# A change to a kernel

A Trainium2 kernel in raw Bass. Each change is traced through the code before it is run; then its result is given, and at the end why.

## The inputs

The reference program's inputs, by name, type and shape:

~~~text
x: float32 [32, 64, 256]
ctx_2048: float32 [32, 64, 256]
L0_xattn_Wh: float32 [2, 128, 128]
L0_xattn_wg_w: float32 [256, 256]
L0_xattn_wo_w: float32 [256, 256]
L0_xattn_gn_gamma: float32 [256]
L0_xattn_gn_beta: float32 [256]
L0_ffn_gate_w: float32 [16, 256]
L0_ffn_w_gate: float32 [16, 176, 256]
L0_ffn_w_up: float32 [16, 176, 256]
L0_ffn_w_down: float32 [16, 256, 176]
L1_ffn_gate_w: float32 [16, 256]
L1_ffn_expert_up_w: float32 [16, 352, 256]
L1_ffn_expert_down_w: float32 [16, 256, 176]
L1_ffn_shared_up_w: float32 [704, 256]
L1_ffn_shared_down_w: float32 [256, 352]
~~~

## The kernel

This version passes the check below. Parts that the changes do not touch are left out, as marked.

~~~python
from contextlib import ExitStack
import numpy as np
import concourse.bass as bass
from concourse import mybir
F32 = mybir.dt.float32
F32R = mybir.dt.float32r
BF16 = mybir.dt.bfloat16
I32 = mybir.dt.int32
U32 = mybir.dt.uint32
ALU = mybir.AluOpType
ACT = mybir.ActivationFunctionType
AX = mybir.AxisListType.X
P = 128
B, S, D = 32, 64, 256
TOK = B * S
NT = TOK // P
DK = D // P
BLK = 512
NBLK = TOK // BLK
TPB = BLK // P
E = 16
HID = 176
SHARED = 352
EXPERT_SLABS = E * HID // P
# ... lines 25 to 33 left out
HPH = HEADS // DK
VW = 2 * (HD + 1)
WCOLS = 3 * DK * P
# ... lines 37 to 39 left out
PREP_FROM = 7
ROUTE_FROM = 7
HALF_HID = HID // 2
WEXP = DK * 2 * HID + 2 * D
REGION = TOK + P
DUMMY = E * REGION
ROW = D + 2 * E
NOWHERE = TOK
TILES = ((TOK - BLK) * TOPK[0] + E * (P - 1)) // P, (TOK * TOPK[1] + E * (P - 1)) // P
FIRST = 0, TILES[0]
XG, YS, META = 4, 4, 16
# ... lines 51 to 53 left out
def retention_mixture_layers(nc, x_d, ctxT_d, keys_d, vals_d, wh_d, wg_d, wo_d, gamma_d, beta_d, router_d,
# ... lines 55 to 59 left out
    with ExitStack() as ctx:
        def sb(name, shape, dt=F32):
            return ctx.enter_context(nc.sbuf_tensor(name, shape, dt))
        def sem(name):
            return ctx.enter_context(nc.semaphore(name))
# ... lines 65 to 70 left out
        offset = sb("offset", [P, 3, NT])
# ... lines 72 to 74 left out
        x_hi_at = nc.sbuf_base
        x_hi = sb("x_hi", [P, 2, DK, BLK], F32R)
        x_lo = sb("x_lo", [P, 2, DK, BLK], F32R)
        arena_at = nc.sbuf_base
        late = E * WEXP + 2 * WCOLS
        arena = sb("arena", [P, late + NT * ROW])
        big = arena[:, 0:4 * TOK]
        experts = arena[:, 0:E * WEXP]
        xT = big[:, 0:DK * TOK].rearrange("p (k n) -> p k n", k=DK)
        qT = big[:, DK * TOK:2 * DK * TOK].rearrange("p (k n) -> p k n", k=DK)
        ctxT = arena[:, 2 * DK * TOK:3 * DK * TOK].rearrange("p (k n) -> p k n", k=DK)
        val_buf = arena[:, 3 * DK * TOK:late]
        row_buf = arena[:, late:late + NT * ROW].rearrange("p (t n) -> p t n", t=NT)
        key_width = 2 * DK * HPH * S
        vals = arena[:, 2 * key_width:2 * key_width + B * PAIRS * VW].rearrange("p (b i w) -> p b i w", b=B, i=PAIRS)
        ring_at = 2 * key_width + B * PAIRS * VW
        sums = arena[:, ring_at:ring_at + RING * (SUMS - 1) * D].rearrange("p (u n d) -> p u n d", u=RING, n=SUMS - 1)
        last_sums = arena[:, 0:2 * NT * D].rearrange("p (n t d) -> p n t d", n=2, t=NT)
        w2 = nc.alloc_sbuf_tensor_at("w2", [P, 2, WCOLS], F32R, offset=arena_at + 4 * E * WEXP)
        kT = val_buf[:, 0:DK * TOK].rearrange("p (k n) -> p k n", k=DK)
        work = sb("work", [P, 8 * BLK])
        def pair_of(at, width):
            return work[:, at:at + 2 * width].rearrange("p (s n) -> p s n", s=2)
# ... lines 98 to 104 left out
        counts, tiles_of, tiles_upto, before, held = (table(E) for _ in range(5))
# ... lines 106 to 151 left out
        weights_at = nc.sbuf_base
        weights = sb("weights", [P, 2, E // HALF, BLK])
        x_third = nc.alloc_sbuf_tensor_at("x_third", [P, 2, DK, BLK], F32R, offset=weights_at)
# ... lines 155 to 161 left out
        place_idx = sb("place_idx", [P, NT, 8], U32)
        meta = sb("meta", [P, META, 2])
        zeros = sb("zeros", [P, P], BF16)
# ... lines 165 to 170 stand in the diff
        h_lo = sb("h_lo", [P, 2, BLK], F32R)
        raw = w_raw[:].rearrange("p s n -> p (s n)")
        xg = raw[:, 0:XG * D].rearrange("p (s n) -> p s n", s=XG)
# ... lines 174 to 179 stand in the diff
        bank = [psum[:, i, :] for i in range(8)]
        prep_bank = bank[5]
        def xn_of(ln, t):
            if ln == 3 or ln == 1 and t >= TPB:
                return row_buf[:, t, 0:D]
# ... lines 185 to 195 stand in the diff
            slot = j % 3
            if slot == 2:
                return x_third[:, 0], x_third[:, 1]
            return x_hi[:, slot], x_lo[:, slot]
# ... lines 200 to 208 left out
            return prep_bank[:, 0:D]
        def logits_at(ln, j):
            at = prep_bank if ln == 1 else bank[1] if j < NBLK - 1 else bank[4]
# ... lines 212 to 218 stand in the diff
            sem(n) for n in ("ident_in", "consts_in", "wh_in", "attw_in"))
        vals_in = [sem(f"vals_in{b}") for b in range(2)]
# ... lines 221 to 227 stand in the diff
            proj_done, x_added = (sem(n) for n in (
                "v_done", "v_evac", "g_done", "g_relu", "gates_ready", "o_done", "gn_var", "gn_ready", "wy_ready",
                "wyT_done", "wyT_evac", "proj_done", "x_added"))
        router_split, logits_done, z_ready, ez_ready, cwp_ready, cwT_done, cwT_evac, weights_done, weights_ready = (
            sem(n) for n in ("router_split", "logits_done", "z_ready", "ez_ready", "cwp_ready", "cwT_done", "cwT_evac",
                             "weights_done", "weights_ready"))
        w_in = [sem(f"w_in{j}") for j in range(RAW)]
        up_hi, down_hi, up_split, down_split, gate_done, up_done, down_done = (
            sem(n) for n in ("up_hi", "down_hi", "up_split", "down_split", "gate_done", "up_done", "down_done"))
        first_up_split, first_down_split = sem("first_up_split"), sem("first_down_split")
        silu_ready, sgc_ready, h_ready, h_hi_ready, h_lo_ready, y_added, yn_ready = (
            sem(n) for n in ("silu_ready", "sgc_ready", "h_ready", "h_hi_ready", "h_lo_ready", "y_added", "yn_ready"))
        keys_in = [sem(f"keys_in{j}") for j in range(3)]
        s_done, s_evac, smax_ready, shifted, probs_ready, pT_done, \
            pT_evac, pv_done, att_added = (sem(n) for n in (
                "s_done", "s_evac", "smax_ready", "shifted",
                "probs_ready", "pT_done", "pT_evac", "pv_done", "att_added"))
        dve_chain, pool_chain, out_done = sem("dve_chain"), sem("pool_chain"), sem("out_done")
        slab_in, slab_hi, slab_split, pad_in, pads_out, experts_in = (
            sem(n) for n in ("slab_in", "slab_hi", "slab_split", "pad_in", "pads_out", "experts_in"))
        mask_ready, place_done, idx_ready, counts_done, lines_ready, lines_done, ids_ready = (
            sem(n) for n in ("mask_ready", "place_done", "idx_ready", "counts_done", "lines_ready", "lines_done",
                             "ids_ready"))
        att_norm, pads_ready, last_done, last_evac = (
            sem(n) for n in ("att_norm", "pads_ready", "last_done", "last_evac"))
        rows_out = [sem(f"rows_out{j}") for j in range(NBLK)]
        sums_set, summed = sem("sums_set"), sem("summed")
        sums_in = [sem(f"sums_in{u}") for u in range(RING // 2)]
        xg_in = [sem(f"xg_in{j}") for j in range(XG)]
        ys_out = [sem(f"ys_out{j}") for j in range(YS)]
        last_clear = sem("last_clear")
        last_in = [sem(f"last_in{b}") for b in range(NBLK)]
        xt_done, xt_evac, eup_done, esilu_ready, eh_ready, eht_done, eht_evac, ey_done, ey_evac, combined = (
            sem(n) for n in ("xt_done", "xt_evac", "eup_done", "esilu_ready", "eh_ready", "eht_done", "eht_evac",
                             "ey_done", "ey_evac", "combined"))
        STEPS = EXPERT_SLABS
        SHARED_STEPS = [(k // SHARED_SLABS, k % SHARED_SLABS, STEPS + k) for k in range(NBLK * SHARED_SLABS)]
        ALL_STEPS = STEPS + NBLK * SHARED_SLABS
# ... lines 266 to 277 stand in the diff
        block = ctx.enter_context(nc.Block())
        @block.sync
        def _(sp):
            sp.dma_start(ident[:], identf_d).then_inc(ident_in, 16)
            for j in range(NBLK):
# ... lines 283 to 286 left out
                cols = slice(BLK * j, BLK * (j + 1))
                sp.dma_start(ctxT[:, :, cols], ctxT_d[:, :, cols]).then_inc(ctx_in[j], 16)
# ... lines 289 to 300 left out
            def zero_rows(sum_d, first, tiles, done):
                src = pad_d[:, 0:D].unsqueeze(1).broadcast_to([P, tiles, D])
                dst = sum_d[first:first + P * tiles, :].rearrange("(t p) d -> p t d", p=P)
# ... lines 304 to 314 left out
            sp.wait_ge(tr_done[0], NT)
# ... lines 316 to 323 left out
            for m in range(RAW, STEPS):
# ... lines 325 to 327 left out
            def send_pads(layer):
                sp.wait_ge(pads_ready, layer + 1)
                for e in range(E):
                    at = sp.value_load(ids[0:1, 3 * P + e:3 * P + e + 1], min_val=0, max_val=E * REGION - P)
                    sp.dma_start(region_d[layer][bass.ds(at, P), :], pad).then_inc(pads_out, 16)
            def load_rows(layer, i):
                if i >= XG:
                    sp.wait_ge(xt_done, i - XG + 1)
# ... lines 336 to 338 left out
                at = sp.value_load(ids[0:1, P + c:P + c + 1], min_val=0, max_val=DUMMY)
                col = sp.value_load(ids[0:1, 2 * P + c:2 * P + c + 1], min_val=D, max_val=ROW - 2)
                sp.dma_start(xg[:, i % XG, :], region_d[layer][bass.ds(at, P), 0:D]).then_inc(xg_in[i % XG], 16)
                sp.dma_start(meta[:, i % META, :], region_d[layer][bass.ds(at, P), bass.ds(col, 2)]) \
                    .then_inc(xg_in[i % XG], 16)
            def all_scattered(upto):
# ... lines 345 to 362 stand in the diff
            def load_sums(t):
                u, row = (t - TPB) % RING, slice(P * (t - TPB), P * (t - TPB + 1))
                at_least(sp, summed, t - TPB - RING // 2 + 1)
                sp.dma_start(x[:, t, :], sums_d[0][row, :]).then_inc(sums_in[u % (RING // 2)], 16)
# ... lines 367 to 387 stand in the diff
            send_pads(1)
            for j in range(NBLK):
                sp.wait_ge(rows_out[j], rows_sent(1, j))
# ... lines 391 to 393 left out
            for i in range(FIRST[1], sum(TILES)):
                load_rows(1, i)
            all_scattered(sum(TILES))
            sp.wait_ge(ey_done, sum(TILES))
# ... lines 398 to 408 left out
        def _(pool):
# ... lines 410 to 414 left out
            def norm_scale(ln, j):
                t = slice(TPB * j, TPB * (j + 1))
# ... lines 417 to 421 left out
                else:
                    below = offset[:, ln - 1, t]
# ... lines 424 to 437 left out
            def first_up(m):
                up = slice(0, 2 * DK * P)
                pool.wait_ge(up_hi, m + 1)
                pool.tensor_tensor(w_lo[:, m, up], w_raw[:, m, up], w_hi[:, m, up], ALU.subtract) \
                    .then_inc(first_up_split, 1)
            for t in range(NT):
                p = t % 2
                if t >= PREP_FROM and (t - PREP_FROM) % TPB == 0:
                    norm_scale(1, (t - PREP_FROM) // TPB)
# ... lines 447 to 457 left out
            def first_down(m):
                down = slice(2 * DK * P, WCOLS)
                pool.wait_ge(down_hi, m + 1)
                pool.tensor_tensor(w_lo[:, m, down], w_raw[:, m, down], w_hi[:, m, down], ALU.subtract) \
                    .then_inc(first_down_split, 1)
            def send_rows(ln, j, first, last):
                layer = ln // 2
                pool.wait_ge(idx_ready, nth(ln, j))
                for t in range(TPB * j + first, TPB * j + last):
# ... lines 467 to 477 left out
            for i in range(FIRST[0], FIRST[1]):
# ... lines 479 to 481 left out
                pool.wait_ge(xg_in[i % XG], 32 * (i // XG + 1))
# ... lines 483 to 487 left out
            def split_slab(m):
                hi, lo = slab_halves(m)
                pool.wait_ge(slab_hi, m + 1)
                pool.tensor_tensor(lo, w_raw[:, m, :], hi.bitcast(F32), ALU.subtract).then_inc(slab_split, 1)
# ... lines 492 to 494 left out
            for t in range(NT):
# ... lines 496 to 502 left out
                pool.tensor_tensor(sc, sc, mx, ALU.subtract).then_inc(shifted, 1)
# ... lines 504 to 516 left out
            for i in range(FIRST[1], sum(TILES)):
                pool.wait_ge(ey_evac, i + 1)
                pool.wait_ge(xg_in[i % XG], 32 * (i // XG + 1))
# ... lines 520 to 524 left out
        def _(act):
            def high(ln, t):
                act.wait_ge(tr_done[ln], t + 1)
                cols = slice(P * (t % TPB), P * (t % TPB + 1))
                act.copy(halves(ln, t // TPB)[0][:, :, cols],
                         tr_bank(ln, t).rearrange("p (k n) -> p k n", k=DK)).then_inc(tr_hi, 1)
# ... lines 531 to 534 left out
            def up_high(m):
                q, r, up = m % 2, m % RAW, slice(0, 2 * DK * P)
                act.wait_ge(w_in[r], 16 * (m // RAW) + 16)
                at_least(act, up_done, m - 1)
                act.copy(w_hi[:, q, up], w_raw[:, r, up]).then_inc(up_hi, 1)
# ... lines 540 to 553 stand in the diff
                         tr_bank(0, t).rearrange("p (k n) -> p k n", k=DK)).then_inc(tr_evac[0], 1)
                if t % TPB == TPB - 1:
                    for n in range(RH * (t // TPB), RH * (t // TPB + 1)):
                        act.wait_ge(k_done, n + 1)
                        act.copy(kT[:, n % RH, BLK * (n // RH):BLK * (n // RH + 1)], bank[4 + n % 2]).then_inc(k_evac, 1)
            for i in range(NT + 3):
                if i < NT:
                    act.wait_ge(v_done, i + 1)
                    at_least(act, o_done, i - 1)
                    act.copy(vt[:, i % 2], bank[3][:, 0:D]).then_inc(v_evac, 1)
# ... lines 564 to 572 left out
                                   scale=gn_rstd[:, p:p + 1]).then_inc(yn_ready, 1)
                if i >= 3:
                    j = i - 3
# ... lines 576 to 585 stand in the diff
                    router_exp(1, (i - 13) // TPB)
                if i == NT // 2:
                    up_high(0)
                if i == 17:
                    act.wait_ge(cwT_done, 1)
                    act.copy(cwT[:], cwT_at).then_inc(cwT_evac, 1)
                    for t in (8, 9):
                        normalise(1, t)
            for t in (10, 11):
                normalise(1, t)
            act.wait_ge(weights_done, 1)
            act.copy(weights[:, 0], psum[:, 4:6, :]).then_inc(weights_ready, 1)
            def slab_high(m):
                act.wait_ge(slab_in, 16 * SHARED_SLABS)
                act.copy(slab_halves(m)[0], w_raw[:, m, :]).then_inc(slab_hi, 1)
            for m in range(STEPS):
                q, r, down = m % 2, m % RAW, slice(2 * DK * P, WCOLS)
                if m + 1 < STEPS:
# ... lines 604 to 607 left out
                at_least(act, down_done, m - 1)
                act.copy(w_hi[:, q, down], w_raw[:, r, down]).then_inc(down_hi, 1)
                if m in (0, 1):
                    copy_pair(2 * TPB + 2 * m)
                if m in (1, 2):
                    for t in (0, 1):
                        normalise(1, 3 * TPB + 2 * (m - 1) + t)
                if m in (4, 5):
                    copy_pair(3 * TPB + 2 * (m - 4))
                act.wait_ge(h_ready, m + 1)
                act.copy(h_hi[:, q], h[:, q]).then_inc(h_hi_ready, 1)
                if m in (2, 6):
                    router_exp(1, 2 + m // 6)
            def queries(t):
                act.wait_ge(tr_done[2], t + 1)
                at_least(act, s_done, t - 1)
                act.copy(q_t[:, t % 2], tr_bank(2, t).rearrange("p (k n) -> p k n", k=DK)).then_inc(tr_evac[2], 1)
            def last_copy(t):
                act.wait_ge(last_done, t + 1)
                act.copy(xT_last[:, t], bank[4 + t % 2][:, 0:D].rearrange("p (k n) -> p k n", k=DK)) \
                    .then_inc(last_evac, 1)
            def expert_tiles(layer):
                first, last = FIRST[layer], FIRST[layer] + TILES[layer]
                for i in range(first, last + 2):
# ... lines 632 to 635 left out
                    if layer == 0 and i in (first + 10, first + 11):
                        normalise(2, i - first - 10)
                    if layer == 0 and i == last:
                        queries(0)
                    if i >= first + 2:
# ... lines 641 to 643 left out
                        act.wait_ge(xg_in[j % XG], 32 * (j // XG + 1))
# ... lines 645 to 647 left out
            for i in range(NT + 2):
                stages = [(j, stage_of(j, i)) for j in range(NBLK - 1)]
                if i >= 2:
# ... lines 651 to 653 left out
                    act.copy(probsT[:, j % 2], psum[:, 2:4, :].rearrange("p k n -> p (k n)")).then_inc(pT_evac, 1)
                for j, m in stages:
                    if m in (1, 2):
                        high(3, TPB * j + 2 * (m - 1))
# ... lines 658 to 662 left out
                if i + 2 < NT and i != 2:
                    if i == 3:
                        normalise(2, 4)
                    normalise(2, i + 2)
                if i + 1 < NT:
                    queries(i + 1)
                for j, m in stages:
                    if m in (0, 1):
                        for t in range(2 * m, 2 * m + 2):
                            normalise(3, TPB * j + t)
                    if m in (1, 2):
                        high(3, TPB * j + 2 * (m - 1) + 1)
# ... lines 675 to 679 left out
            for t in range(NT - TPB, NT):
                normalise(3, t)
            for b, m, n in SHARED_STEPS:
                q, k = n % 2, n - STEPS
# ... lines 684 to 689 left out
                if k in (6, 7):
                    high(3, 3 * TPB + 2 * (k - 6))
                act.wait_ge(h_ready, n + 1)
                act.wait_ge(down_done, n - 1)
                act.copy(h_hi[:, q], h[:, q]).then_inc(h_hi_ready, 1)
# ... lines 695 to 697 left out
                if k in (6, 7):
                    high(3, 3 * TPB + 2 * (k - 6) + 1)
# ... lines 700 to 703 left out
        def _(dve):
# ... lines 705 to 726 left out
            def normalise(t):
                if t % TPB == 0:
                    dve.wait_ge(rstd_ready[0], t // TPB + 1)
                at_least(dve, tr_done[0], t - 3)
                dve.tensor_scalar(xn_of(0, t), x[:, t, :], mean_var[:, 0, t, 0:1], rstd[:, 0, t:t + 1],
                                  ALU.subtract, ALU.mult).then_inc(xn_ready[0], 1)
            def split_routers():
                whole = router[:].rearrange("p (k e) -> p k e", e=E)
                chain(dve.tensor_copy(router_parts[:, :, 0], whole))
                dve.tensor_tensor(router_parts[:, :, 1], whole, router_parts[:, :, 0].bitcast(F32),
                                  ALU.subtract).then_inc(router_split, 1)
            def low(ln, t):
                dve.wait_ge(tr_hi, TPB * (ln // 2) + t + 1)
# ... lines 740 to 745 stand in the diff
                zj = z[:] if ln == 1 else z1[:, j]
                dve.wait_ge(logits_done, NBLK * (ln // 2) + j + 1)
                chain(dve.tensor_copy(zj, logits_at(ln, j)[:, :, 0]))
# ... lines 749 to 751 left out
                dve.tensor_tensor(zj, zj, over(zmax[:]), ALU.subtract).then_inc(z_ready, 1)
# ... lines 753 to 760 left out
            def router_groups(ln, j):
                if ln // 2 == 1:
# ... lines 763 to 771 left out
                    for g in range(GROUPS):
                        e = slice(g * E // GROUPS, (g + 1) * E // GROUPS)
# ... lines 774 to 791 left out
            def router_norm(ln, j):
                own = row_buf[:, TPB * j:TPB * (j + 1), D:ROW].rearrange("p t (e c) -> p t e c", c=2)
                if ln == 1:
                    dve.tensor_copy(own[:, :, :, 0].bitcast(I32),
                                    over(places[:, C_TOKEN + TPB * j:C_TOKEN + TPB * (j + 1)]))
                    chain(dve.tensor_copy(own[:, :, :, 1], cw[:]))
                else:
                    chain(dve.tensor_reduce(zsum[:], cw[:], AX, ALU.add))
                    chain(dve.tensor_scalar(zsum[:], zsum[:], 1e-20, None, ALU.add))
                    chain(dve.reciprocal(zrec[:], zsum[:]))
                    dve.tensor_copy(own[:, :, :, 0].bitcast(I32),
                                    over(places[:, C_ROW + TPB * j:C_ROW + TPB * (j + 1)]))
                    chain(dve.tensor_tensor(own[:, :, :, 1], cw[:], over(zrec[:]), ALU.mult))
            def row_places(ln, j):
                dve.wait_ge(place_done, nth(ln, j))
                own = mask[:, TPB * j:TPB * (j + 1)]
                chain(dve.tensor_tensor(placed[:], place_at(ln, j), own, ALU.mult))
                for t in range(TPB):
                    last = dve.max(place_top[:, t, :], placed[:, t, :])
                chain(last)
                dve.tensor_scalar(place_idx[:, TPB * j:TPB * (j + 1)], place_top[:], -1.0, None,
                                  ALU.add).then_inc(idx_ready, 1)
            def weight_parts():
                parts = [cwp[:, :, E * k:E * (k + 1)] for k in range(3)]
                chain(dve.tensor_copy(parts[0], cw[:]))
                chain(dve.tensor_tensor(z[:], cw[:], parts[0], ALU.subtract))
                chain(dve.tensor_copy(parts[1], z[:]))
                dve.tensor_tensor(parts[2], z[:], parts[1], ALU.subtract).then_inc(cwp_ready, 1)
            for j in range(NBLK):
                dve.wait_ge(x_in[j], 16)
                norm_stats(0, j)
                if j != 1:
                    for t in range(TPB * max(j - 1, 0), TPB * max(j, 1)):
                        normalise(t)
            for t in range(NT - TPB, NT):
                normalise(t)
# ... lines 828 to 840 left out
            for a in range(2):
                rows = slice(S * a, S * (a + 1))
# ... lines 843 to 845 left out
            for i in range(NT + 3):
# ... lines 847 to 860 left out
                if i >= 3:
                    j = i - 3
                    dve.wait_ge(proj_done, j + 1)
# ... lines 864 to 871 stand in the diff
                    router_softmax(1, (i - 13) // TPB)
                if i in (14, 18):
                    router_choose(1, (i - 14) // TPB)
# ... lines 875 to 885 left out
            def tables_rest():
# ... lines 887 to 892 left out
                chain(dve.tensor_tensor(row_at, number, base_at, ALU.subtract))
# ... lines 894 to 904 left out
            def add_sum(n):
                through = STEPS + SHARED_SLABS * n
                b = max(n - 1, 0)
                dve.wait_ge(down_done, through)
                xs = x[:, TPB * b:TPB * (b + 1), :].rearrange("p (k t) d -> p k (t d)", k=2)
                dve.tensor_tensor(xs, xs, psum[:, 6:8, :], ALU.add).then_inc(y_added, 1)
            def split_up(m):
                up = slice(0, 2 * DK * P)
                dve.wait_ge(up_hi, m + 1)
                dve.tensor_tensor(w_lo[:, m % 2, up], w_raw[:, m % RAW, up], w_hi[:, m % 2, up].bitcast(F32),
                                  ALU.subtract).then_inc(up_split, 1)
            def split_down(m):
                down = slice(2 * DK * P, WCOLS)
# ... lines 918 to 925 stand in the diff
                if 2 <= m + 1 < STEPS:
                    split_up(m + 1)
                dve.wait_ge(silu_ready, m + 1)
                dve.tensor_tensor(sgc[:, q], sg[:, q], weights[:, 0, m // HALF_SLABS], ALU.mult).then_inc(sgc_ready, 1)
                dve.wait_ge(up_done, m + 1)
                dve.wait_ge(sgc_ready, m + 1)
# ... lines 932 to 937 stand in the diff
                    router_softmax(1, 2 + m // 7)
                if m in (4, 8):
                    router_choose(1, 2 + m // 8)
                if m in (5, 9):
                    router_norm(1, 2 + m // 9)
                    row_places(1, 2 + m // 9)
# ... lines 944 to 950 left out
                at_least(dve, down_done, m - 1)
                dve.tensor_tensor(h_lo[:, q], h[:, q], h_hi[:, q].bitcast(F32), ALU.subtract).then_inc(h_lo_ready, 1)
            def expert_tiles(layer):
                first, last = FIRST[layer], FIRST[layer] + TILES[layer]
                for i in range(first - 1, last + 1):
# ... lines 956 to 959 left out
                    if layer == 0 and i == first - 1:
                        add_sum(0)
                        dve.wait_ge(y_added, 1)
                    if layer == 0 and first < i <= first + TPB:
                        tile_stats(2, i - first - 1)
                    if i >= first + 1:
# ... lines 966 to 969 left out
                    if first <= i < last:
# ... lines 971 to 985 left out
            for i in range(NT + 2):
                stages = [(j, stage_of(j, i)) for j in range(NBLK - 1)]
                for j, m in stages:
                    if m == 6:
                        row_places(3, j)
                    if m in (1, 2):
                        low(3, TPB * j + 2 * (m - 1))
                if i < NT:
                    dve.wait_ge(s_done, i + 1)
# ... lines 995 to 1013 left out
                for t in TAKEN.get(i, ()):
                    take_sums(t)
                for j, m in stages:
                    if m in (1, 2):
                        low(3, TPB * j + 2 * (m - 1) + 1)
# ... lines 1019 to 1023 left out
                    if m == 5:
                        router_choose(3, j)
                        router_norm(3, j)
# ... lines 1027 to 1029 left out
            for b, m, n in SHARED_STEPS:
                q, k = n % 2, n - STEPS
# ... lines 1032 to 1039 left out
                if k == 1:
                    router_choose(3, 2)
                    router_norm(3, 2)
                if k == 2:
                    router_shift(3, 3)
                    row_places(3, 2)
# ... lines 1046 to 1049 left out
                if k == 4:
                    router_norm(3, 3)
                if k == 5:
                    row_places(3, 3)
                    tables_start(1)
                    tables_rest()
                if k in (6, 7):
                    low(3, 3 * TPB + 2 * (k - 6))
# ... lines 1058 to 1060 left out
                dve.wait_ge(down_done, n - 1)
                dve.tensor_tensor(h_lo[:, q], h[:, q], h_hi[:, q].bitcast(F32), ALU.subtract).then_inc(h_lo_ready, 1)
                if k in (6, 7):
                    low(3, 3 * TPB + 2 * (k - 6) + 1)
            add_sum(NBLK)
            expert_tiles(1)
            for b in range(NBLK):
                part = slice(TPB * b, TPB * (b + 1))
# ... lines 1069 to 1072 left out
        def _(pe):
            def transposes(ln, t):
                pe.wait_ge(xn_ready[ln], t + 1)
                at_least(pe, tr_evac[ln], t if ln else t - 3)
                for k in range(DK):
                    last = pe.transpose(tr_bank(ln, t)[:, P * k:P * (k + 1)],
                                        xn_of(ln, t)[:, P * k:P * (k + 1)], ident[:])
                last.then_inc(tr_done[ln], 1)
# ... lines 1081 to 1084 left out
            def logits(ln, t):
                layer, j, i = ln // 2, t // TPB, t % TPB
                pe.wait_ge(tr_evac[ln], t + 1)
                tile = slice(P * i, P * (i + 1))
                out = logits_at(ln, j)[:, i]
                w = [router_parts[:, layer * DK + k] for k in range(DK)]
                hi, lo = halves(ln, j)
                pe.matmul(out, hi[:, 0, tile], w[0], start=True, stop=False)
                for k in range(DK):
                    pe.matmul(out[:, 0], lo[:, k, tile], w[k][:, 0], start=False, stop=False)
                last = pe.matmul(out, hi[:, 1, tile], w[1], start=False, stop=True)
                if i == TPB - 1:
# ... lines 1097 to 1103 stand in the diff
                                            xn_of(1, t + u)[:, P * k:P * (k + 1)], ident[:])
                last.then_inc(tr_done[1], 2)
            def native_logits(j):
                pe.wait_ge(tr_evac[1], TPB * (j + 1))
                at_least(pe, idx_ready, j - 1)
                for t in range(TPB):
                    for k in range(DK):
                        last = pe.matmul(logits_at(1, j)[:, t, 0], xT_routed[:, t, P * k:P * (k + 1)],
                                         router[:, E * k:E * (k + 1)], start=k == 0, stop=k == DK - 1)
                last.then_inc(logits_done, 1)
# ... lines 1114 to 1123 left out
            def places_of(ln, j):
                pe.wait_ge(mask_ready, nth(ln, j))
                at_least(pe, idx_ready, nth(ln, j) - 1)
                out = place_at(ln, j)
                def add(to, lhsT, what, start=False, stop=False):
                    return pe.matmul(to, lhsT, what, start=start, stop=stop, skip_group_check=True)
                add(out, ones, bases.unsqueeze(1).broadcast_to([P, TPB, E]), start=True)
                for t in range(TPB if ln == 1 else 0, TPB * j):
                    add(out, ones, mask[:, t].unsqueeze(1).broadcast_to([P, TPB, E]))
                for i in range(TPB - 1):
                    add(out[:, i + 1:], ones,
                        mask[:, TPB * j + i].unsqueeze(1).broadcast_to([P, TPB - 1 - i, E]))
                add(out, upto, mask[:, TPB * j:TPB * (j + 1)], stop=True).then_inc(place_done, 1)
            def total_counts(ln):
                first = TPB if ln == 1 else 0
                pe.wait_ge(idx_ready, nth(ln, NBLK - 1) if ln == 1 else nth(ln, NBLK - 3))
                for t in range(first, NT):
                    last = pe.matmul(bank[5][:, TPB * E:TPB * E + E], ones, mask[:, t], start=t == first, stop=t == NT - 1)
# ... lines 1142 to 1160 left out
            pe.wait_ge(tr_evac[0], NT)
            for n in range(RH * NBLK):
                hd, cols = n // NBLK, slice(BLK * (n % NBLK), BLK * (n % NBLK + 1))
                at_least(pe, q_evac, n - 1)
                pe.matmul(bank[2 + n % 2], wh[:, hd, :], xT[:, hd, cols], start=True, stop=True).then_inc(q_done, 1)
            pe.wait_ge(q_evac, RH * NBLK)
            pe.wait_ge(k_evac, RH * NBLK)
            for hd in range(RH):
                for b in range(B):
                    seq = slice(S * b, S * (b + 1))
# ... lines 1171 to 1173 left out
            def values_and_gate(i):
                tile = slice(P * i, P * (i + 1))
# ... lines 1176 to 1183 left out
            def half(m, out, base):
                for k in range(DK):
                    w = slice(base + P * k, base + P * (k + 1))
                    last = three(out, (w_hi[:, m % 2, w], w_lo[:, m % 2, w]), (x_hi[:, 0, k], x_lo[:, 0, k]),
# ... lines 1188 to 1193 stand in the diff
                half(0, bank[2], DK * P).then_inc(up_done, 1)
            values_and_gate(0)
            pe.wait_ge(ret_attn, 1)
            pe.matmul(bank[7][:, 0:RH * S], dup, attn, start=True, stop=True).then_inc(ret_dup, 1)
            for i in range(NT + 4):
# ... lines 1199 to 1216 left out
                if 4 <= i:
                    p = (i - 4) % 2
                    pe.wait_ge(wyT_evac, i - 3)
                    at_least(pe, x_added, i - 5)
                    for k in range(DK):
# ... lines 1222 to 1231 stand in the diff
                if i == 16:
                    native_logits(1)
                if i == 17:
                    pe.wait_ge(z_ready, 2)
                    combine_weights()
# ... lines 1237 to 1243 stand in the diff
                if m < 2:
                    pe.wait_ge(first_down_split, m + 1)
                else:
# ... lines 1247 to 1251 left out
                for t in range(TPB):
                    tile = slice(P * t, P * (t + 1))
# ... lines 1254 to 1257 left out
                    last = pe.matmul(out, h_lo[:, q, tile], right[0], start=False, stop=m == STEPS - 1,
                                     skip_group_check=True)
                last.then_inc(down_done, 1)
            pe.wait_ge(x_added, NT)
            for m in range(STEPS):
# ... lines 1263 to 1265 left out
                elif m > 1:
                    pe.wait_ge(up_split, m - 1)
                at_least(pe, silu_ready, m - 1)
# ... lines 1269 to 1274 stand in the diff
                if m == 5:
                    places_of(1, 2)
                    transpose_pair(3 * TPB + 2)
                if m == 9:
                    places_of(1, 3)
# ... lines 1280 to 1287 stand in the diff
                    pe.wait_ge(weights_ready, 1)
                    transpose_pair(2 * TPB)
                if m == 4:
# ... lines 1291 to 1295 left out
            down(STEPS - 1)
            def expert_tiles(layer):
                first, end = FIRST[layer], FIRST[layer] + TILES[layer]
                at = {}
                for i in range(first - 1, end + 2):
                    if i + 1 < end:
                        t = i + 1
                        pe.wait_ge(xg_in[t % XG], 32 * (t // XG + 1))
                        at_least(pe, xt_evac, t - 1)
                        for k in range(DK):
                            last = pe.transpose(bank[t % 2][:, P * k:P * (k + 1)], xg[:, t % XG, P * k:P * (k + 1)],
# ... lines 1307 to 1311 left out
                    if first <= i < end:
                        pe.wait_ge(xt_evac, i + 1)
                        at_least(pe, eh_ready, i - 1)
                        c = i - first
                        at[i] = pe.value_load(ids[0:1, c:c + 1], min_val=0, max_val=(E - 1) * WEXP)
                        for k in range(DK):
                            last = pe.matmul(bank[2 + i % 2][:, 0:2 * HID], xTe[:, i % 2, P * k:P * (k + 1)],
                                             experts[:, bass.ds(at[i] + 2 * HID * k, 2 * HID)],
                                             start=k == 0, stop=k == DK - 1)
                        last.then_inc(eup_done, 1)
                    if first <= i - 1 < end:
# ... lines 1323 to 1329 left out
                    if first <= i - 2:
# ... lines 1331 to 1333 left out
                        if j == first:
                            pe.wait_ge(y_added, 1 + NBLK * layer)
                        for k in range(2):
                            last = pe.matmul(bank[6 + j % 2][:, 0:D], hTe[0:HALF_HID, j % 2, P * k:P * (k + 1)],
                                             experts[0:HALF_HID, bass.ds(at[j] + (2 * DK * HID + D * k), D)],
# ... lines 1339 to 1341 left out
            pe.wait_ge(silu_ready, STEPS)
            pe.wait_ge(h_ready, STEPS)
# ... lines 1344 to 1346 left out
            for i in range(NT + 2):
                stages = [(j, stage_of(j, i)) for j in range(NBLK - 1)]
                for j, m in stages:
                    if m == 6:
                        pe.wait_ge(att_norm, i - 2)
                        places_of(3, j)
                    if m in (1, 2):
                        pe.wait_ge(tr_evac[2], min(i + 1, NT))
                        transposes(3, TPB * j + 2 * (m - 1))
                if i < NT:
                    p = i % 2
                    pe.wait_ge(keys_in[key_slot(i)], keys_loaded(i))
                    keys = keys_at(i).rearrange("p (g b n) -> p g b n", g=DK, b=2)
                    pe.wait_ge(tr_evac[2], i + 1)
                    at_least(pe, s_evac, i - 1)
                    for g in range(DK):
                        out = bank[4 + 2 * p + g]
                        pe.matmul(out, identb[:], cbig[:], start=True, stop=False, skip_group_check=True)
                        for b in range(2):
                            q = slice(S * b, S * (b + 1))
# ... lines 1367 to 1369 left out
                    last.then_inc(s_done, 1)
                sent = max([0] + [TPB * j + min(2 * m, TPB) - (m < 3) for j, m in stages if m >= 1])
                at_least(pe, tr_evac[3], sent)
                if i + 1 < NT:
                    transposes(2, i + 1)
                for j, m in stages:
                    if m in (2, 3):
                        pe.wait_ge(att_norm, i - 2)
                        for t in range(2 * (m - 2), 2 * (m - 2) + 2):
                            logits(3, TPB * j + t)
                if i >= 2:
# ... lines 1381 to 1385 left out
                    shifts = sum(m >= 4 for _, m in stages)
                    if shifts > 0:
                        pe.wait_ge(z_ready, NBLK + shifts)
                    placed_blocks = sum(m >= 6 for _, m in stages)
                    if placed_blocks > 0:
                        pe.wait_ge(idx_ready, NBLK - 1 + placed_blocks)
                    for b in range(2):
                        for n in range(PAIRS):
                            q = slice(P * n + S * b, P * n + S * (b + 1))
# ... lines 1395 to 1397 left out
                for j, m in stages:
                    if m in (1, 2):
                        pe.wait_ge(tr_evac[2], min(i + 2, NT))
# ... lines 1401 to 1410 left out
            def slab_up(m, base, out, j):
                hi, lo = slab_halves(m)
                xs = halves(3, j)
                for k in range(DK):
                    w = slice(base + P * k, base + P * (k + 1))
                    last = three(out, (hi[:, w], lo[:, w]), (xs[0][:, k], xs[1][:, k]), k == 0, k == DK - 1)
                return last
            def slab_down(b, m, n):
# ... lines 1419 to 1426 left out
                for t in range(TPB):
                    tile = slice(P * t, P * (t + 1))
# ... lines 1429 to 1434 left out
                last.then_inc(down_done, 1)
# ... lines 1436 to 1442 left out
            def last_logits():
                pe.wait_ge(last_evac, TPB)
                for t in range(TPB):
                    for k in range(DK):
                        at = E * (DK + k)
                        last = pe.matmul(logits_at(3, 3)[:, t, 0], xT_last[:, t, k], router[:, at:at + E],
# ... lines 1449 to 1451 left out
            for t in (2, 3):
                logits(3, 2 * TPB + t)
            for b, m, n in SHARED_STEPS:
                q, k = n % 2, n - STEPS
                pe.wait_ge(slab_split, m + 1)
                pe.wait_ge(silu_ready, n - 1)
                if m == 0:
                    pe.wait_ge(tr_evac[3], TPB * (b + 1))
# ... lines 1460 to 1467 left out
                if k == 5:
                    places_of(3, 3)
# ... lines 1470 to 1491 left out
def masks():
    f = np.float32
    gam = (1.0 - f(2.0) ** (-5.0 - np.arange(RH, dtype=f))).astype(f)
    at = np.arange(S, dtype=f)
# ... lines 1496 to 1507 left out
    at = np.arange(P)
# ... lines 1509 to 1587 left out
~~~

## The check

Each version is built for the chip and then run in the instruction-level simulator with its race detector on. The run must end, and the outputs must be finite and agree with the reference within bounds. A version can fail by a data race, a semaphore race, a deadlock, NaN or inf, wrong values, a read of memory that it has not written, or a refusal by the build. The simulator fills memory that was never written with NaN and refuses most reads of bytes that still belong to an earlier tile.

## Change 1, to the kernel above

~~~diff
--- before.py
+++ after.py
@@ -165,6 +165,7 @@
         pad = xn[:, 1].rearrange("p t n -> p (t n)")[:, 0:ROW]
         w_raw = sb("w_raw", [P, RAW, WCOLS])
         sel = sb("sel", [P, E // HALF, P], BF16)
+        keys_1_at = nc.sbuf_base
         w_hi = sb("w_hi", [P, 2, WCOLS], F32R)
         w_lo = sb("w_lo", [P, 2, WCOLS], F32R)
         h_hi = sb("h_hi", [P, 2, BLK], F32R)
@@ -174,6 +175,8 @@
         ys = raw[:, XG * D:(XG + YS) * D].rearrange("p (s n) -> p s n", s=YS)
         xTe, hTe = (raw[:, (XG + YS + 2 * n) * D:(XG + YS + 2 * n + 2) * D].rearrange("p (s n) -> p s n", s=2)
                     for n in range(2))
+        keys_1 = nc.alloc_sbuf_tensor_at("keys_1", [P, key_width], F32, offset=keys_1_at)
+        keys_2 = nc.alloc_sbuf_tensor_at("keys_2", [P, key_width], F32, offset=x_hi_at)
         xT_routed = nc.alloc_sbuf_tensor_at("xT_routed", [P, TPB, D], F32, offset=x_hi_at + 4 * DK * BLK)
         xT_last = raw[:, 0:TPB * D].rearrange("p (t k n) -> p t k n", t=TPB, k=DK)
         psum = ctx.enter_context(nc.psum_tensor("psum", [P, 8, 512], F32))
@@ -185,11 +188,11 @@
             return xn[:, t // 2 % 2 if ln == 0 else 0, t % 2]
         def place_at(ln, j):
             first = PAIRS * VW + TPB * 2 * E if ln == 3 and j < 2 else 0
-            return bank[3 if (ln, j) == (1, 1) else 1 if ln == 3 and j < 2 else 5][:, first:first + TPB * E].rearrange("p (t e) -> p t e", t=TPB)
+            return bank[1 if ln == 3 and j < 2 else 5][:, first:first + TPB * E].rearrange("p (t e) -> p t e", t=TPB)
         def nth(ln, j):
             return j if ln == 1 else NBLK + j
         def native(ln, j):
-            return ln == 1 and j > 0 or ln == 3 and j == NBLK - 1
+            return ln == 1 or ln == 3 and j == NBLK - 1
         def stage_of(j, i):
             return i - TPB * j - ROUTE_FROM
         def halves(ln, j):
@@ -212,7 +215,7 @@
             return at[:, PAIRS * VW:PAIRS * VW + TPB * 2 * E].rearrange("p (t k e) -> p t k e", t=TPB, k=2)
         cwT_at = prep_bank.bitcast(BF16)[:, 0:BLK]
         def pair_bank(t):
-            return bank[5] if t // TPB == 1 else bank[4]
+            return bank[5] if t // TPB < 2 else bank[4]
         x_in = [sem(f"x_in{j}") for j in range(NBLK)]
         ctx_in = [sem(f"ctx_in{j}") for j in range(NBLK)]
         ident_in, consts_in, wh_in, attw_in = (
@@ -221,7 +224,7 @@
         var_ready, rstd_ready, xn_ready, tr_done, tr_evac = (
             [sem(f"{n}{ln}") for ln in range(4)]
             for n in ("var_ready", "rstd_ready", "xn_ready", "tr_done", "tr_evac"))
-        memset_done, tr_hi = sem("memset_done"), sem("tr_hi")
+        memset_done, tr_hi, x_split = sem("memset_done"), sem("tr_hi"), sem("x_split")
         q_done, k_done, q_evac, k_evac, ret_scores, ret_attn, ret_dup, ret_diag = (
             sem(n) for n in ("q_done", "k_done", "q_evac", "k_evac", "ret_scores", "ret_attn", "ret_dup", "ret_diag"))
         v_done, v_evac, g_done, g_relu, gates_ready, o_done, gn_var, gn_ready, wy_ready, wyT_done, wyT_evac, \
@@ -266,12 +269,13 @@
         def rows_sent(layer, j):
             return 16 * TPB * sum(TOPK[n] for n in range(layer + 1) if n == 1 or j > 0)
         def key_slot(t):
-            return t % 3 if t < TPB else 1 + t % 2
+            return 0 if t < 3 else 2 - t % 2
         def keys_loaded(t):
-            return 16 * (1 + sum(key_slot(n) == key_slot(t) for n in range(t)))
+            return 48 if t < 3 else 16 * ((t - 1) // 2)
         def keys_at(t):
-            at = (late, 0, key_width)[key_slot(t)]
-            return arena[:, at:at + key_width]
+            if t < 3:
+                return (arena[:, late:late + key_width], keys_1[:], keys_2[:])[t]
+            return arena[:, key_width * (t % 2):key_width * (t % 2 + 1)]
         def at_least(eng, semaphore, value):
             if not isinstance(value, int) or value > 0:
                 eng.wait_ge(semaphore, value)
@@ -345,18 +349,20 @@
                 for u in range(YS):
                     sp.wait_ge(ys_out[u], 16 * ((upto - 1 - u) // YS + 1))
             def load_keys(t):
-                at_least(sp, s_done, max([n + 1 for n in range(t) if key_slot(n) == key_slot(t)], default=0))
+                if t > 4:
+                    sp.wait_ge(s_done, t - 1)
                 sp.dma_start(keys_at(t), keys_d[t]).then_inc(keys_in[key_slot(t)], 16)
             send_pads(0)
             for j in range(1, NBLK):
                 sp.wait_ge(rows_out[j], rows_sent(0, j))
             sp.wait_ge(pads_out, 16 * (E + 2))
             sp.wait_ge(down_split, STEPS - 2)
+            sp.wait_ge(down_done, STEPS)
             sp.wait_ge(ids_ready, 1)
             for i in range(FIRST[0], FIRST[1]):
                 load_rows(0, i)
-                if i == XG:
-                    load_keys(0)
+                if i in (XG, 2 * XG, 3 * XG):
+                    load_keys(i // XG - 1)
             def load_values(b):
                 n = B // NBLK
                 sp.dma_start(vals[:, n * b:n * (b + 1)], vals_d[b]).then_inc(vals_in[min(b, 1)], 16)
@@ -367,21 +373,23 @@
                 for n in range(1, SUMS):
                     sp.dma_start(sums[:, u, n - 1, :], sums_d[n][row, :]).then_inc(sums_in[u % (RING // 2)], 16)
             sp.wait_ge(ey_done, TILES[0])
-            load_keys(1)
-            load_values(0)
             all_scattered(FIRST[1])
             for t in range(TPB, 2 * TPB):
                 load_sums(t)
-            load_keys(2)
-            for t in range(3, NT):
+            load_values(0)
+            load_keys(3)
+            load_keys(4)
+            for t in range(8, 11):
+                load_sums(t)
+            for t in range(5, NT):
                 load_keys(t)
-                if 2 < t < 2 + NBLK:
-                    load_values(t - 2)
                 if t == 5:
                     for m in range(SHARED_SLABS):
                         sp.dma_start(w_raw[:, m, :], w1_d[m]).then_inc(slab_in, 16)
-                if t + 5 < NT:
-                    load_sums(t + 5)
+                if t - 4 < NBLK:
+                    load_values(t - 4)
+                if t + 6 < NT:
+                    load_sums(t + 6)
             sp.wait_ge(att_added, NT)
             for e in range(E):
                 load_experts(e, wexp_d)
@@ -540,14 +548,23 @@
             def normalise(ln, t):
                 if t % TPB == 0:
                     act.wait_ge(rstd_ready[ln], t // TPB + 1)
-                if ln == 1 and t < TPB or ln == 2:
-                    at_least(act, tr_done[ln], t - 1)
+                if ln == 1 and t < TPB:
+                    at_least(act, tr_done[1], t // 2 * 2)
+                if ln == 2:
+                    at_least(act, tr_done[2], t - 1)
                 act.activation(xn_of(ln, t), x[:, t, :], ACT.Identity, bias=offset[:, ln - 1, t:t + 1],
                                scale=rstd[:, ln, t:t + 1]).then_inc(xn_ready[ln], 1)
             def copy_pair(t):
                 act.wait_ge(tr_done[1], t + 2)
+                if t >= TPB:
+                    act.wait_ge(x_split, 2)
                 act.copy(xT_routed[:, t % TPB:t % TPB + 2], pair_bank(t).rearrange("p (u n) -> p u n", u=2)) \
                     .then_inc(tr_evac[1], 2)
+            def high_pair(t):
+                cols = slice(P * t, P * (t + 2))
+                act.copy(x_hi[:, 0, :, cols].rearrange("p k (u n) -> p k u n", u=2),
+                         xT_routed[:, t:t + 2].rearrange("p u (k n) -> p k u n", k=DK)).then_inc(tr_hi, 2)
+            NORMALISED = {7: (0,), 8: (1,), 9: (2, 3), 10: (4,), 11: (5,), 12: (6, 7)}
             for t in range(NT):
                 act.wait_ge(tr_done[0], t + 1)
                 act.copy(xT[:, :, P * t:P * (t + 1)],
@@ -576,10 +593,12 @@
                     act.wait_ge(wyT_done, j + 1)
                     at_least(act, proj_done, j - 1)
                     act.copy(wyT[:, j % 2], bank[4][:, 0:D]).then_inc(wyT_evac, 1)
-                if PREP_FROM < i <= PREP_FROM + TPB:
-                    high(1, i - PREP_FROM - 1)
-                if PREP_FROM <= i < PREP_FROM + 2 * TPB:
-                    normalise(1, i - PREP_FROM)
+                if i in (10, 11):
+                    copy_pair(2 * (i - 10))
+                for t in NORMALISED.get(i, ()):
+                    normalise(1, t)
+                if i in (11, 12):
+                    high_pair(2 * (i - 11))
                 if i in (14, 15):
                     copy_pair(TPB + 2 * (i - 14))
                 if i in (13, 17):
@@ -740,6 +759,13 @@
                 (hi, lo), cols = halves(ln, t // TPB), slice(P * (t % TPB), P * (t % TPB + 1))
                 dve.tensor_tensor(lo[:, :, cols], tr_bank(ln, t).rearrange("p (k n) -> p k n", k=DK),
                                   hi[:, :, cols].bitcast(F32), ALU.subtract).then_inc(tr_evac[ln], 1)
+            def low_pair(t):
+                dve.wait_ge(tr_hi, t + 2)
+                cols = slice(P * t, P * (t + 2))
+                dve.tensor_tensor(x_lo[:, 0, :, cols].rearrange("p k (u n) -> p k u n", u=2),
+                                  xT_routed[:, t:t + 2].rearrange("p u (k n) -> p k u n", k=DK),
+                                  x_hi[:, 0, :, cols].bitcast(F32).rearrange("p k (u n) -> p k u n", u=2),
+                                  ALU.subtract).then_inc(x_split, 1)
             def over(a, n=E):
                 return a.unsqueeze(2).broadcast_to([P, TPB, n])
             def router_shift(ln, j):
@@ -864,8 +890,8 @@
                     dve.tensor_tensor(x[:, j, :], x[:, j, :], bank[6 + j % 2][:, 0:D], ALU.add).then_inc(x_added, 1)
                     dve.wait_ge(x_added, j + 1)
                     tile_stats(1, j)
-                if PREP_FROM < i <= PREP_FROM + TPB:
-                    low(1, i - PREP_FROM - 1)
+                if i in (12, 13):
+                    low_pair(2 * (i - 12))
                 if i in (12, 16):
                     router_shift(1, (i - 12) // TPB)
                 if i in (13, 17):
@@ -918,8 +944,6 @@
                 dve.wait_ge(down_hi, m + 1)
                 dve.tensor_tensor(w_lo[:, m % 2, down], w_raw[:, m % RAW, down], w_hi[:, m % 2, down].bitcast(F32),
                                   ALU.subtract).then_inc(down_split, 1)
-            router_norm(1, 1)
-            row_places(1, 1)
             dve.wait_ge(weights_ready, 1)
             for m in range(STEPS):
                 q = m % 2
@@ -932,6 +956,9 @@
                 dve.tensor_tensor(h[:, q], sgc[:, q], bank[2 + q], ALU.mult).then_inc(h_ready, 1)
                 if m >= 2:
                     split_down(m)
+                if m == 0:
+                    router_norm(1, 1)
+                    row_places(1, 1)
                 if m in (2, 6):
                     router_shift(1, 2 + m // 6)
                 if m in (3, 7):
@@ -1097,7 +1124,7 @@
                     last.then_inc(logits_done, 1)
             def transpose_pair(t):
                 pe.wait_ge(xn_ready[1], t + 2)
-                pe.wait_ge(tr_evac[1], t)
+                at_least(pe, tr_evac[1], t)
                 for u in range(2):
                     for k in range(DK):
                         last = pe.transpose(pair_bank(t)[:, D * u + P * k:D * u + P * (k + 1)],
@@ -1188,6 +1215,7 @@
                                  k == 0, k == DK - 1)
                 return last
             def first_gate():
+                pe.wait_ge(x_split, 2)
                 pe.wait_ge(first_up_split, 1)
                 half(0, bank[0], 0).then_inc(gate_done, 1)
             def first_half_up():
@@ -1222,10 +1250,10 @@
                         last = pe.matmul(bank[6 + p][:, 0:D], wyT[:, p, P * k:P * (k + 1)], wo[:, k, :],
                                          start=k == 0, stop=k == DK - 1)
                     last.then_inc(proj_done, 1)
-                if PREP_FROM + 1 < i <= PREP_FROM + 1 + TPB:
-                    logits(1, i - PREP_FROM - 2)
-                if PREP_FROM < i <= PREP_FROM + TPB:
-                    transposes(1, i - PREP_FROM - 1)
+                if i in (9, 10):
+                    transpose_pair(2 * (i - 9))
+                if i == 12:
+                    native_logits(0)
                 if i in (14, 15):
                     pe.wait_ge(z_ready, 1)
                     transpose_pair(TPB + 2 * (i - 14))
@@ -1237,7 +1265,6 @@
                     first_gate()
                 if i == 18:
                     first_half_up()
-            places_of(1, 1)
             spread_weights()
             def down(m):
                 q = m % 2
@@ -1269,6 +1296,7 @@
                 if m > 0:
                     half(m, bank[q], 0).then_inc(gate_done, 1)
                 if m == 1:
+                    places_of(1, 1)
                     transpose_pair(2 * TPB + 2)
                 if m in (2, 6):
                     native_logits(2 + m // 6)
@@ -1280,8 +1308,6 @@
                 if m == 14:
                     turn_lines(0)
                 at_least(pe, h_ready, m - 1)
-                if m == 1:
-                    pe.wait_ge(idx_ready, 1)
                 if m > 0:
                     half(m, bank[2 + q], DK * P).then_inc(up_done, 1)
                 if m == 0:
~~~

### Trace

1. The diff, in order.
 - `keys_1` (over `w_hi`) and `keys_2` (over `x_hi`) are new aliases.
 - `place_at(1,1)` moves from bank 3 to bank 5. `native(1,0)` becomes true. `pair_bank` gives bank 5 for t < 8.
 - Semaphore `x_split` is new. `key_slot`, `keys_loaded` and `keys_at` change.
 - Sync gets a new `load_keys` wait, a wait on `down_done`, key loads at i = 4, 8, 12, and a new order of values, keys and sums.
 - ACT gets new `normalise` waits, `copy_pair` waiting on `x_split`, `high_pair`, and the `NORMALISED` table replacing `high(1,..)` and the old `normalise(1,..)` schedule.
 - DVE gets `low_pair` at 12 and 13. `router_norm(1,1)` and `row_places(1,1)` move into m == 0.
 - PE gets `transpose_pair(0)`, `transpose_pair(2)`, `native_logits(0)` at 12 and an `x_split` wait in `first_gate`. `places_of(1,1)` moves to m == 1, and the `idx_ready` wait goes.

2. Key aliases. `x_hi` is 2·2·512·4 = 8192 bytes, and `xT_routed` starts at byte 4096. `w_hi` is 6144 bytes. HPH is left out, so `key_width` cannot be formed exactly. Can the loads overwrite live weights? `sp.wait_ge(down_done, STEPS)` holds both loads until the last down matmul, and matmuls complete in order. The printed later writer of `x_hi[:, 0]`, `high(3,0)`, follows PE transposes at i = 8, after keys_2 is read at i = 2. The aliases close.

3. Key counts. t = 0, 1, 2 share slot 0 and wait for 48, the full count. t = 3 gives slot 1, count 16. t = 4 gives slot 2, count 16. t = 5 gives slot 1, count 32. t = 15 gives slot 1, 16·7 = 112, the seventh of its loads. `load_keys(5)` waits s_done 4, so tile 3 was read and its wait passed. No partial count is waited on.

4. Sums order. `load_sums(8..10)` now stand before `load_keys(5)`. `normalise(2,4)` at ACT i = 3 needs `rstd_ready[2]` at 2, so tiles 4 to 7 must be summed by then, with keys 0 to 3 only. The loads can proceed. `TAKEN` and `RING` are left out, so this rests on that dependence.

5. Bank 5 in preparation. `transpose_pair(2)` waits tr_evac 2. `native_logits(0)` waits tr_evac 4. `transpose_pair(4)` waits z_ready 1. Bank 5 passes from owner to owner with waits.

6. xn slots. Tile 2 reuses tile 0's slot, and `t // 2 * 2` = 2 requires the whole first pair transposed. ACT i = 9 waits for the end of PE i = 9. The old `high(1,1)` at i = 9 had the same need. It closes.

7. xT_routed reuse. `copy_pair(4)` waits tr_done 6, which follows `native_logits(0)` on PE, and waits x_split 2 for both DVE reads. It closes. `x_lo` for `first_gate` is closed by x_split 2.

8. `high_pair` reads `xT_routed`, written on ACT by `copy_pair`, with no wait of its own. For pair 0 at i = 11, `copy_pair(2)` has just waited tr_done 4, whose transposes waited tr_evac 2, so the first copy is ordered. For pair 2 at i = 12, the `tr_evac` count of 4 is first awaited by PE in `native_logits(0)` at the end of PE i = 12. The printed ACT waits before `high_pair(2)` do not come from behind it. The Trainium skill reports that same-engine program order alone can give stale reads for some dependent operands. Intervening ACT instructions make a hardware error unlikely, but the edge is not written as a wait. This is a possible race.

9. `NORMALISED` has `10: (4,)`, where tile 4 used to run at i = 11. `normalise(1,4)` has t % 4 == 0, so it executes `act.wait_ge(rstd_ready[1], 2)`. Who raises it? Pool calls `norm_scale(1, 1)` at t = 11, since (11 − 7) // 4 = 1, and that line did not move. The second block's scale needs statistics of tiles 4 to 7.

10. Tile 7 on DVE: j = i − 3 = 7 gives i = 10, waiting proj_done 8. PE produces projection 7 under `4 <= i` with i − 4 = 7, so at PE i = 11. That projection waits wyT_evac 8, which ACT supplies at i = 10 before its normalise. That link alone is satisfiable.

11. Does PE reach that projection while ACT stands at i = 10? PE executes its queue in order, and the value, retention and wyT work of an iteration sits before the projection, in lines left out. The printed part shows `values_and_gate(0)` before the loop and all values going through `bank[3][:, 0:D]`, copied by ACT at iteration i. If the loop runs `values_and_gate(i + 1)`, PE i = 11 writes tile 12 into bank 3 and must have v_evac 12. An output matmul of tile 11 needs vt of tile 11, also v_evac 12. ACT raises that only at the start of i = 11.

12. The cycle would be: ACT i = 10 waits rstd_ready[1] at 2; Pool t = 11 waits tile 7's statistics; DVE waits proj_done 8; PE i = 11 waits v_evac 12; ACT has not reached i = 11. At the old i = 11, ACT had already issued that evacuation. Pool t = 10 must also finish before t = 11, and any need of its body for ACT's later `yn_ready` adds a second cycle. Block 0 agrees: `PREP_FROM` = 7 for both Pool's scale and ACT's tile 0, so tile 4 belongs with 11 on the same skew.

13. Places. `places_of(1,1)` at m == 1 needs mask_ready 1, from `router_choose(1,1)` at DVE i = 18. `row_places(1,1)` stands after h of m = 0 on DVE. PE has issued both halves of m = 0 by then, and for m = 1 waits h_ready 0 only. `split_up(2)` comes later on DVE. No cycle here. `places_of(1,2)` waits idx_ready 1, taking over the removed wait.

14. Weighing. The aliases, key counts and bank handovers are held by waits. The unawaited ACT copy at i = 12 is a possible race, but it lies after i = 10. The early tile 4 comes first and would stop every schedule if PE's iteration 11 needs ACT's evacuation of the same index, which the single bank 3 suggests. The unseen PE and Pool lines leave some doubt. A deadlock is the forecast.

Verdict before the run: it deadlocks (chance of passing: 27 in 100).

### Result

The version failed with a data race.

~~~text
RaceCondition: Single-core race (core 0)
READ(xT_routed_53) without proper synchronization with prior op WRITE(xT_routed_53) which is Activation instruction #76, but this READ is only synchronized with Activation instructions through #75.
Prior Instruction I-7639 : ACT TensorCopy out=[dt.float32@xT_routed_53_set+512:[[1024, 128], [1, 512]]] in=[dt.float32@psum_set+2560:[[4096, 128], [1, 512]]]  update:S[tr_evac1]+=2
Current Instruction I-7656 : ACT TensorCopy out=[dt.float32r@x_hi_set+256:[[2048, 128], [512, 2], [1, 256]]] in=[dt.float32@xT_routed_53_set+512:[[1024, 128], [128, 2], [256, 2], [1, 128]]]  update:S[tr_hi]+=2
~~~

## Trying a fix

Step 8 found it: ACT I-7639 is `copy_pair(2)`, writing `xT_routed` at +512 and raising `tr_evac1` by 2; I-7656 is `high_pair(2)`, synchronized only through #75, while that copy is #76. `high_pair` must itself wait for its pair's count, `t + 2`.

~~~diff
--- before.py
+++ after.py
@@ -562,4 +562,5 @@
                     .then_inc(tr_evac[1], 2)
             def high_pair(t):
+                act.wait_ge(tr_evac[1], t + 2)
                 cols = slice(P * t, P * (t + 2))
                 act.copy(x_hi[:, 0, :, cols].rearrange("p k (u n) -> p k u n", u=2),
~~~

`high_pair(0)` now waits for 2 and `high_pair(2)` for 4, counts raised by copies already issued on ACT, so no cycle arises. At the wait for 2, the second copy's increment is ordered after the first through PE's `tr_evac[1]` wait in `transpose_pair(2)`. The failing read comes after the early tile 4 in ACT's order, which weakens the deadlock forecast. The later key, value and sums loads remain a risk, since `TAKEN` and `RING` are left out. Chance of passing: 84 in 100.

The patched version passed the check.

The pass shows that the check finds no second fault behind the race and that step 12's deadlock does not arise; it is no run on a chip. The patch cures the fault: ACT now waits for the copy's completion, and only overlap between the pair's copy and its read is given up. For pair 0 the wait repeats an order already present. A wait for 4 before `high_pair(2)` alone would also serve.

## Why change 1 failed

The message gives the rule: program order on ACT does not cover a read of what ACT wrote. Before the change `high(1, t)` read PSUM after `tr_done`, another engine's count, and PE read `xT_routed` behind `tr_evac[1]`.

Chip harm is unclear. The Trainium skill's VectorE page reports stale same-engine reads between consecutive operations, removed by one intervening DVE operation; here `normalise` calls stand between, on ScalarE.

The trace in hindsight. Step 8 found the exact pair and the reason pair 0 was safe, but called it "a possible race". Both instructions have fixed places on ACT, and no printed wait carries the edge on any schedule, so it should have been rated as nearly certain under the race detector; only lines that are left out, such as ACT lines 564 to 572, could have carried it, and the message shows that none did. The intervening instructions it mentioned bear on the chip only, not on the check, and its "unlikely" carries a measurement with an intervening DVE operation over to ScalarE.

Steps 11, 12 and 14 went wrong. They took "If the loop runs `values_and_gate(i + 1)`", and with it a need for `v_evac` 12 ahead of projection 7, from no printed line, and ranked that conditional cycle first. The patched version keeps `10: (4,)` and the same `act.wait_ge(rstd_ready[ln], t // TPB + 1)` and passes, so the cycle does not exist. The links that are printed (`wyT_evac` 8 raised at ACT i = 10, before `normalise`) had already closed in step 10. Step 12's claim that tile 4 "belongs with 11" inferred a dependence from an old schedule. The missing wait of step 8, traced through the printed lines, should have ranked above it.

Two smaller slips do not touch the result. Step 13 says that `places_of(1,2)` takes over the removed `idx_ready` wait. The removed wait stood before the m = 1 half into `bank[2 + q]`, which is bank 3, where `place_at(1,1)` used to lie. With the places in bank 5, the next user is `native_logits(2)` at m == 2, and its own `at_least(pe, idx_ready, j - 1)` waits for 1 before `places_of(1,2)` at m == 5. Step 2 says that HPH is left out, but `HPH = HEADS // DK` is printed and the value of HEADS is what is missing.

To carry over. When a change makes an engine read a buffer that the same engine wrote, find for each trip the wait or explicit drain that covers the write. The first trip may be covered through another engine while the last is not.
